# Attention block: PSUM banks redistributed between key scores and row-maximum products, three each, rotated by a shared table

A Trainium2 kernel in raw Bass, reviewed for correctness before it was run.

## The reference

~~~python
import numpy as np
import jax
import jax.numpy as jnp
def _softmax(x, axis=-1):
    return jax.nn.softmax(x, axis=axis)
def _gelu(x):
    return jax.nn.gelu(x, approximate=True)
def _silu(x):
    return jax.nn.silu(x)
def _sigmoid(x):
    return jax.nn.sigmoid(x)
def _layernorm(x, axis=-1, eps=1e-05):
    m = jnp.mean(x, axis=axis, keepdims=True)
    v = jnp.var(x, axis=axis, keepdims=True)
    return (x - m) / jnp.sqrt(v + eps)
def _scatter_add(tgt, idx, src, axis=0):
    return tgt.at[idx].add(src)
def _segment_sum(src, seg, n):
    return jax.ops.segment_sum(src, seg, n)
kernel_name = 'mk_seq_preln_d1_jaxref_r4_537309'
def setup_inputs(seed: int=0):
    np.random.seed(seed)
    _w = jnp.asarray
    def _L0_attn_setup():
        import jax, jax.numpy as jnp
        import numpy as np
        B, T, E, H = (2, 512, 256, 16)
        D = E // H
        key = jax.random.key(seed)
        k = jax.random.split(key, 6)
        return {'x': jax.random.normal(k[0], (B, T, E), dtype=jnp.float32), 'w_att_val': jax.random.normal(k[1], (H, D, D), dtype=jnp.float32) * (6.0 / D) ** 0.5, 'wv_w': jax.random.normal(k[2], (E, E), dtype=jnp.float32) * E ** (-0.5), 'wv_b': jnp.zeros((E,), dtype=jnp.float32), 'out_w': jax.random.normal(k[3], (E, E), dtype=jnp.float32) * E ** (-0.5), 'out_b': jnp.zeros((E,), dtype=jnp.float32)}
    _L0_attn_in = _L0_attn_setup()
    def _L0_ffn_setup():
        import jax, jax.numpy as jnp
        import numpy as np
        BLOCK = 16
        _GRID = jnp.array([0.0, 0.5, 1.0, 1.5, 2.0, 3.0, 4.0, 6.0], dtype=jnp.float32)
        _MID = jnp.array([0.25, 0.75, 1.25, 1.75, 2.5, 3.5, 5.0], dtype=jnp.float32)
        def fp4_quant_dequant(x):
            shape = x.shape
            xb = x.reshape(shape[:-1] + (shape[-1] // BLOCK, BLOCK))
            scale = jnp.max(jnp.abs(xb), axis=-1, keepdims=True) / 6.0
            scale = jnp.maximum(scale, jnp.float32(1e-12))
            xn = xb / scale
            idx = jnp.searchsorted(_MID, jnp.abs(xn))
            q = _GRID[idx] * jnp.sign(xn) * scale
            return q.reshape(shape)
        def fp4_linear(x, w):
            xq = fp4_quant_dequant(x)
            wq = fp4_quant_dequant(w)
            return jnp.einsum('bsk,nk->bsn', xq, wq)
        key = jax.random.key(seed)
        k1, k2, k3, k4 = jax.random.split(key, 4)
        H, I = (256, 704)
        x = jax.random.normal(k1, (4, 1024, H), dtype=jnp.float32)
        w_gate = jax.random.normal(k2, (I, H), dtype=jnp.float32) * 0.02
        w_up = jax.random.normal(k3, (I, H), dtype=jnp.float32) * 0.02
        w_down = jax.random.normal(k4, (H, I), dtype=jnp.float32) * 0.02
        return {'x': x, 'w_gate': w_gate, 'w_up': w_up, 'w_down': w_down}
    _L0_ffn_in = _L0_ffn_setup()
    _d = {'L0_attn_x': _L0_attn_in['x'], 'L0_attn_w_att_val': _L0_attn_in['w_att_val'], 'L0_attn_wv_w': _L0_attn_in['wv_w'], 'L0_attn_wv_b': _L0_attn_in['wv_b'], 'L0_attn_out_w': _L0_attn_in['out_w'], 'L0_attn_out_b': _L0_attn_in['out_b'], 'L0_ffn_w_gate': _L0_ffn_in['w_gate'], 'L0_ffn_w_up': _L0_ffn_in['w_up'], 'L0_ffn_w_down': _L0_ffn_in['w_down']}
    _x0 = _d['L0_attn_x']
    _d['L0_attn_x'] = jax.random.normal(jax.random.fold_in(jax.random.key(seed), 1), (16, 512, 256), dtype=_x0.dtype)
    del _x0
    return _d
def reference(L0_attn_x, L0_attn_w_att_val, L0_attn_wv_w, L0_attn_wv_b, L0_attn_out_w, L0_attn_out_b, L0_ffn_w_gate, L0_ffn_w_up, L0_ffn_w_down):
    def _L0_attn_ref(x, w_att_val, wv_w, wv_b, out_w, out_b):
        import jax, jax.numpy as jnp
        import numpy as np
        B, T, E, H = (2, 512, 256, 16)
        D = E // H
        b, t, e = x.shape
        h, d, _ = w_att_val.shape
        x_h = x.reshape(b, t, h, d).transpose(0, 2, 1, 3)
        xw = jnp.einsum('bhtd,hde->bhte', x_h, w_att_val)
        att = jnp.einsum('bhte,bhse->bhts', xw, x_h) / jnp.sqrt(jnp.asarray(d, x.dtype))
        att = jax.nn.softmax(att, axis=-1)
        vx = x @ wv_w.T + wv_b
        vx = vx.reshape(b, t, h, d).transpose(0, 2, 1, 3)
        o = jnp.einsum('bhts,bhsd->bhtd', att, vx)
        o = o.transpose(0, 2, 1, 3).reshape(b, t, e)
        return o @ out_w.T + out_b
    def _L0_ffn_ref(x, w_gate, w_up, w_down):
        import jax, jax.numpy as jnp
        import numpy as np
        BLOCK = 16
        _GRID = jnp.array([0.0, 0.5, 1.0, 1.5, 2.0, 3.0, 4.0, 6.0], dtype=jnp.float32)
        _MID = jnp.array([0.25, 0.75, 1.25, 1.75, 2.5, 3.5, 5.0], dtype=jnp.float32)
        def fp4_quant_dequant(x):
            shape = x.shape
            xb = x.reshape(shape[:-1] + (shape[-1] // BLOCK, BLOCK))
            scale = jnp.max(jnp.abs(xb), axis=-1, keepdims=True) / 6.0
            scale = jnp.maximum(scale, jnp.float32(1e-12))
            xn = xb / scale
            idx = jnp.searchsorted(_MID, jnp.abs(xn))
            q = _GRID[idx] * jnp.sign(xn) * scale
            return q.reshape(shape)
        def fp4_linear(x, w):
            xq = fp4_quant_dequant(x)
            wq = fp4_quant_dequant(w)
            return jnp.einsum('bsk,nk->bsn', xq, wq)
        gate = fp4_linear(x, w_gate)
        y = fp4_linear(x, w_up)
        h = jax.nn.silu(gate) * y
        return fp4_linear(h, w_down)
    x = L0_attn_x
    x = x + _L0_attn_ref(_layernorm(x, axis=-1), L0_attn_w_att_val, L0_attn_wv_w, L0_attn_wv_b, L0_attn_out_w, L0_attn_out_b)
    x = x + _L0_ffn_ref(_layernorm(x, axis=-1), L0_ffn_w_gate, L0_ffn_w_up, L0_ffn_w_down)
    return x
_drawn_inputs = setup_inputs
def setup_inputs(seed=0):
    import zlib
    import numpy as np
    out = dict(_drawn_inputs(seed))
    spreads = {'L0_attn_wv_b': (0.0, 0.1), 'L0_attn_out_b': (0.0, 0.1)}
    factors = {}
    for name, (base, spread) in spreads.items():
        noise = np.random.default_rng([zlib.crc32(name.encode()), seed]).standard_normal(out[name].shape)
        drawn = base * np.exp(spread * noise) if base else spread * noise
        out[name] = jnp.asarray(drawn.astype(out[name].dtype))
    for name, factor in factors.items():
        out[name] = (out[name] * factor).astype(out[name].dtype)
    return out
~~~

## The kernel before

This version passed the check below.

Parts that the change does not touch are left out, as marked.

~~~python
import concourse.bass as bass
from concourse import mybir
from contextlib import ExitStack
F32 = mybir.dt.float32
F32R = mybir.dt.float32r
U32 = mybir.dt.uint32
I32 = mybir.dt.int32
ALU = mybir.AluOpType
ACT = mybir.ActivationFunctionType
AX = mybir.AxisListType
P = 128
B, T, E = 16, 512, 256
H, D = 16, 16
I = 704
TT = T // P
TILES = B * TT
HALVES = E // P
HH = H // HALVES
QUAD = 4
QUADS = H // QUAD
BLK = 16
VW = 32
KM = 96
KS = KM + 2
FK = [(k * P, min(P, I - k * P)) for k in range((I + P - 1) // P)]
CH = I // 2
EXPONENT = 0x7F800000
ROUND_ADD = (22 << 23) + (1 << 22)
ROUND_MIN = (127 << 23) + ROUND_ADD
SHIFT_MIN = 2.0 ** 22 + 2
TIE_DOWN = 1.0 - 2.0 ** -22
SCALE_MIN = 1e-12
EPS = 1e-5
def spread(ap, n):
    return ap.unsqueeze(2).broadcast_to([ap.shape[0], ap.shape[1], n])
def blocks(ap):
    return ap.rearrange("p (k n) -> p k n", n=BLK)
def fp4_quantize(dve, src, out, work, magnitude, scale, inverse, step, done):
    f = blocks(src)
    if not (isinstance(done, int) and done == 0):
        dve.wait_ge(step, done)
    dve.tensor_reduce(scale, f, AX.X, ALU.max, apply_absolute_value=True).then_inc(step, 1)
# ... lines 43 to 60 left out
    dve.tensor_tensor(blocks(out), blocks(work), spread(scale, BLK), ALU.mult).then_inc(step, 1)
    return done + 9
FP4_STEPS = 9
def wait(eng, semaphore, count):
    if not (isinstance(count, int) and count <= 0):
        eng.wait_ge(semaphore, count)
def rounds(eng, body, first, loop, last):
    for n in range(first, 2 * loop[0]):
        body(n, n % 2)
    with eng.Fori(*loop) as b:
# ... lines 71 to 74 left out
def build(nc, x, w_att, wv_w, wv_b, out_w, out_b, w_gate, w_up, w_down, out):
    def dram(name, shape, dt):
        return nc.dram_tensor(name, shape, dt, kind="Internal").ap()
# ... lines 78 to 82 left out
    with whole:
        def sb(name, shape, dt=F32, ctx=whole):
            return ctx.enter_context(nc.sbuf_tensor(name, shape, dt))
        x_all = sb("x_all", [P, TILES, E])
        ident = sb("ident", [P, P])
        gate_up_T = sb("gate_up_T", [P, HALVES, 2 * I])
        down_T = sb("down_T", [P, len(FK), E])
        out_T = sb("out_T", [P, HALVES, E])
        out_bias = sb("out_bias", [P, E])
# ... lines 92 to 110 left out
def weights_block(nc, ctx, x, w_att, wv_w, wv_b, out_w, out_b, w_gate, w_up, w_down,
                  x_all, ident, minus_half, eps, gate_up_T, down_T, out_T, out_bias,
                  qw_high, qw_low, vw_high, vw_low, v_bias):
    def sb(name, shape, dt=F32):
        return ctx.enter_context(nc.sbuf_tensor(name, shape, dt))
    def sem(name):
        return ctx.enter_context(nc.semaphore(name))
    NGU = 2 * I // P
    SPLIT, REST = I // P, I % P
# ... lines 120 to 130 left out
    bank = [ctx.enter_context(nc.psum_tensor(f"turn{k}", [P, 512], F32)) for k in range(8)]
# ... lines 132 to 144 left out
    VALUE_TURNS = HALVES * HALVES
# ... lines 146 to 148 left out
    for n in range(HALVES):
        for k, (at, width) in enumerate(FK):
            turns.append((dn[:, n, at:at + width], down_T[0:width, k, n * P:(n + 1) * P], 2 * FP4_STEPS, None))
    with nc.Block() as block:
        @block.sync
# ... lines 154 to 186 left out
        def _(act):
# ... lines 188 to 191 left out
            for n, (src, dst, _, _) in enumerate(turns):
                act.wait_ge(turned, n + 1)
                rows = dst.shape[0]
                act.activation(dst, bank[n % 8][0:rows, 0:P], ACT.Copy).then_inc(moved, 1)
        @block.tensor
        def _(pe):
            pe.wait_ge(ident_made, 1)
            for n, (src, dst, steps, other) in enumerate(turns):
                if other is not None:
                    pe.wait_ge(*other)
                if steps:
# ... lines 203 to 205 left out
                rows = dst.shape[0]
                pe.transpose(bank[n % 8][0:rows, 0:P], src, ident[:, :]).then_inc(turned, 1)
        @block.vector
        def _(dve):
# ... lines 210 to 235 left out
def prepare_block(nc, ctx, x_all, ident, minus_half, eps, x_split, q_split, values,
                  qw_high, qw_low, vw_high, vw_low, v_bias):
    def sb(name, shape, dt=F32):
        return ctx.enter_context(nc.sbuf_tensor(name, shape, dt))
    def sem(name):
        return ctx.enter_context(nc.semaphore(name))
    def pair(name, shape, dt=F32):
        return [sb(f"{name}{u}", shape, dt) for u in range(2)]
    stats = pair("stats", [P, TT, 6])
    mean_var = pair("mean_var", [P, TT, 2])
# ... lines 246 to 250 left out
    turn_bank = [[ctx.enter_context(nc.psum_tensor(f"xt{u}{a}", [P, T], F32)) for a in range(HALVES)]
                 for u in range(2)]
    q_bank = [ctx.enter_context(nc.psum_tensor(f"qb{a}", [P, T], F32)) for a in range(HALVES)]
    v_bank = [ctx.enter_context(nc.psum_tensor(f"vb{a}", [P, E], F32)) for a in range(2)]
# ... lines 255 to 262 left out
    ROUNDS = (-3, (1, B // 2 - 2), B)
    def exists(n):
        return not isinstance(n, int) or 0 <= n < B
    def stored(n, u, per_batch):
        return (n - u) * (per_batch * 8) + per_batch * 16
    with nc.Block() as block:
        @block.gpsimd
# ... lines 270 to 282 left out
        def _(dve):
            def low_x(n, u):
                wait(dve, x_stored[u], stored(n - 2, u, 2) if not isinstance(n, int) or n >= 2 else 0)
                for a in range(HALVES):
                    dve.wait_ge(xh_done, HALVES * n + a + 1)
# ... lines 288 to 302 left out
            def low_q(n, u):
                wait(dve, q_stored[u], stored(n - 2, u, 2) if not isinstance(n, int) or n >= 2 else 0)
                for a in range(HALVES):
                    dve.wait_ge(qh_done, HALVES * n + a + 1)
# ... lines 307 to 309 left out
            def take_values(n, u):
                wait(dve, v_stored[u], stored(n - 2, u, 1) if not isinstance(n, int) or n >= 2 else 0)
                for s in range(TT):
                    dve.wait_ge(v_made, TT * n + s + 1)
# ... lines 314 to 318 left out
            def body(n, u):
# ... lines 320 to 327 left out
                if exists(n + 3):
                    if not exists(n + 2):
                        dve.wait_ge(bn_done, TT * (n + 4))
                    mean_variance(1 - u)
# ... lines 332 to 336 left out
        def _(act):
            def body(n, u):
                if exists(n + 1):
                    wait(act, x_stored[1 - u], stored(n - 1, 1 - u, 2) if not isinstance(n, int) or n >= 1 else 0)
                    for a in range(HALVES):
                        act.wait_ge(x_turned, HALVES * (n + 1) + a + 1)
                        act.activation(xh[1 - u][:, a, :], turn_bank[1 - u][a][:, :], ACT.Copy).then_inc(xh_done, 1)
                if exists(n):
                    wait(act, q_stored[u], stored(n - 2, u, 2) if not isinstance(n, int) or n >= 2 else 0)
                    for a in range(HALVES):
                        act.wait_ge(q_made, HALVES * n + a + 1)
# ... lines 348 to 351 left out
        def _(pe):
            def turn(n, u):
                wait(pe, xl_done, HALVES * (n - 1))
                for a in range(HALVES):
                    for s in range(TT):
                        if a == 0:
                            pe.wait_ge(xn_done, TT * n + s + 1)
                        t = pe.transpose(turn_bank[u][a][:, s * P:(s + 1) * P],
                                         xn[u][:, s, a * P:(a + 1) * P], ident[:, :])
                    t.then_inc(x_turned, 1)
            def products(n, u):
                for a in range(HALVES):
                    pe.wait_ge(xl_done, HALVES * n + a + 1)
                    wait(pe, ql_done, HALVES * (n - 1) + a + 1)
                    terms = [(qw_low, xl), (qw_low, xh), (qw_high, xl), (qw_high, xh)]
                    for k, (w, xs) in enumerate(terms):
                        m = pe.matmul(q_bank[a][:, :], w[:, a, :], xs[u][:, a, :],
                                      start=(k == 0), stop=(k == len(terms) - 1))
                    m.then_inc(q_made, 1)
                for s in range(TT):
                    wait(pe, v_done, TT * n + s - 1)
                    terms = [(xs, w, a) for xs, w in ((xl, vw_low), (xl, vw_high), (xh, vw_low), (xh, vw_high))
                             for a in range(HALVES)]
                    for k, (xs, w, a) in enumerate(terms):
                        m = pe.matmul(v_bank[s % 2][:, :], xs[u][:, a, s * P:(s + 1) * P], w[:, a, :],
                                      start=(k == 0), stop=(k == len(terms) - 1))
                    m.then_inc(v_made, 1)
            def body(n, u):
                if exists(n + 1):
                    turn(n + 1, 1 - u)
                if exists(n):
                    products(n, u)
            rounds(pe, body, *ROUNDS)
        @block.sync
        def _(sp):
            def rows(t, n, hl):
                return t[bass.ds(n, 1), :, hl].rearrange("o a d h t -> (d h) (o a) t")
            def body(n, u):
                if exists(n + 1):
                    m, w = n + 1, 1 - u
                    sp.wait_ge(xl_done, HALVES * m + HALVES)
                    sp.dma_start(rows(x_split, m, 0), xh[w][:, :, :].bitcast(F32)).then_inc(x_stored[w], 16)
                    sp.dma_start(rows(x_split, m, 1), xl[w][:, :, :].bitcast(F32)).then_inc(x_stored[w], 16)
                if exists(n):
                    sp.wait_ge(ql_done, HALVES * n + HALVES)
                    sp.dma_start(rows(q_split, n, 0), qh[u][:, :, :].bitcast(F32)).then_inc(q_stored[u], 16)
                    sp.dma_start(rows(q_split, n, 1), ql[u][:, :, :].bitcast(F32)).then_inc(q_stored[u], 16)
                    sp.wait_ge(v_done, TT * n + TT)
                    sp.dma_start(values[bass.ds(n, 1)].rearrange("o s p c -> p (o s) c"), v[u][:, :, :])\
                      .then_inc(v_stored[u], 16)
            rounds(sp, body, *ROUNDS)
            for u in range(2):
                sp.wait_ge(x_stored[u], 32 * (B // 2))
                sp.wait_ge(q_stored[u], 32 * (B // 2))
                sp.wait_ge(v_stored[u], 16 * (B // 2))
def attention_block(nc, ctx, x_all, ident, out_T, out_bias, x_split, q_split, values, max_rows):
    def sb(name, shape, dt=F32):
        return ctx.enter_context(nc.sbuf_tensor(name, shape, dt))
    def pb(name, shape):
        return ctx.enter_context(nc.psum_tensor(name, shape, F32))
    def sem(name):
        return ctx.enter_context(nc.semaphore(name))
    q_stack = [sb(f"q_stack{g}", [P, QUAD, T], F32R) for g in range(QUADS)]
    x_stack = [sb(f"x_stack{g}", [P, QUAD, T], F32R) for g in range(QUADS)]
    v_dense = [sb(f"v_dense{g}", [P, TT, QUAD * D]) for g in range(QUADS)]
    v = [sb(f"v_quad{g}", [P, TT, QUAD, VW]) for g in range(QUADS)]
    probs = [sb(f"probs{j}", [P, QUAD, T]) for j in range(TT)]
    pv_rows = [sb(f"pv_rows{u}", [P, T]) for u in range(2)]
    o_rows = sb("o_rows", [P, TT, E])
    o_T = [sb(f"o_T{a}", [P, T]) for a in range(HALVES)]
    neg_max = [sb(f"neg_max{u}", [P, QUAD * TT]) for u in range(2)]
    max_cols = [sb(f"max_cols{u}", [P, 2 * QUAD * TT]) for u in range(2)]
    max_turned = [sb(f"max_turned{u}", [P, 2 * QUAD * TT]) for u in range(2)]
    recip = sb("recip", [P, TT, QUAD])
    scores = [pb(f"scores{u}", [P, T]) for u in range(2)]
    max_bank = [pb(f"max_bank{s}", [P, T]) for s in range(TT)]
    pv = pb("pv", [P, T])
    misc = pb("misc", [P, T])
    stack_loaded = [sem(f"stack_loaded{g}") for g in range(QUADS)]
    max_loaded = [sem(f"max_loaded{g}") for g in range(QUADS)]
    v_loaded = [sem(f"v_loaded{g}") for g in range(QUADS)]
    STACK = 6 * 16
    zeros_set, ones_set, v_spread = sem("zeros_set"), sem("ones_set"), sem("v_spread")
    bias_added, max_stored = sem("bias_added"), sem("max_stored")
    m_ready, m_used, m_split, m_low, m_turned = (
        sem(n) for n in ("m_ready", "m_used", "m_split", "m_low", "m_turned"))
    s_ready, p_ready, pv_done, pv_saved = (
        sem(n) for n in ("s_ready", "p_ready", "pv_done", "pv_saved"))
    misc_ready, misc_used, recip_done = sem("misc_ready"), sem("misc_used"), sem("recip_done")
    LAST = B * QUADS - 1
    def use(kind, b):
        if isinstance(b, int) and b == 0:
            return {"rows0": 0, "rows1": 1, "rows2": 2}[kind]
        if isinstance(b, int) and b == B:
            order = ("rows3", "turn0", "turn1", "proj0", "proj1")
        else:
            order = ("rows3", "turn0", "turn1", "proj0", "rows0", "proj1", "rows1", "rows2")
        return 8 * b - 5 + order.index(kind)
    IN_STEP = {(0, 2): "rows3", (0, 3): "turn0", (1, 0): "turn1", (1, 1): "proj0",
               (1, 2): "rows0", (1, 3): "proj1", (2, 2): "rows1", (3, 2): "rows2"}
    def stands(kind, first):
        return kind is not None and not (first and kind in ("rows3", "turn0", "turn1", "proj0", "proj1"))
    with nc.Block() as block:
        @block.gpsimd
        def _(pool):
            for g in range(QUADS):
                pool.memset(x_stack[g][96:KS, :, :].bitcast(F32), 1.0).then_inc(ones_set, 1)
            pool.wait_ge(ones_set, QUADS)
            for g in range(QUADS):
                pool.memset(v[g][:, :, :, D:VW], 0.0).then_inc(ones_set, 1)
            pool.wait_ge(ones_set, 2 * QUADS)
            for g in range(QUADS):
                pool.memset(v[g][:, :, :, D:D + 1], 1.0).then_inc(ones_set, 1)
            pool.wait_ge(ones_set, 3 * QUADS)
            def quad(b, g, first):
                i = QUADS * b + g
                pool.wait_ge(v_loaded[g], 16 * (b + 1))
                if not first:
                    pool.wait_ge(pv_done, TT * (i - QUADS) + TT)
                at = x_all[:, bass.ds(i, 1), :].rearrange("p o e -> p (o e)")
                pool.tensor_tensor(at, at, out_bias[:, :], ALU.add).then_inc(bias_added, 1)
                pool.tensor_copy(v[g][:, :, :, 0:D], v_dense[g][:, :, :].rearrange("p s (h d) -> p s h d", d=D))\
                    .then_inc(v_spread, 1)
            for g in range(QUADS):
                quad(0, g, True)
            with pool.Fori(1, B) as b:
                for g in range(QUADS):
                    quad(b, g, False)
        @block.sync
        def _(sp):
            def load_stacks(b, g):
                a, h0 = g * QUAD // HH, g * QUAD % HH
                for k in range(4):
                    src = q_split[bass.ds(b, 1), a, k // 2, :, h0:h0 + QUAD, :]
                    sp.dma_start(q_stack[g][D * k:D * k + D, :, :].bitcast(F32), src.rearrange("o d h t -> (o d) h t"))\
                      .then_inc(stack_loaded[g], 16)
                for k in range(2):
                    src = x_split[bass.ds(b, 1), a, :, :, h0:h0 + QUAD, :]
                    sp.dma_start(x_stack[g][2 * D * k:2 * D * k + 2 * D, :, :].bitcast(F32),
                                 src.rearrange("o l d h t -> (o l d) h t")).then_inc(stack_loaded[g], 16)
            def load_values(b, g):
                src = values[bass.ds(b, 1), :, :, g * QUAD * D:(g + 1) * QUAD * D]
                sp.dma_start(v_dense[g][:, :, :], src.rearrange("o s p c -> p (o s) c")).then_inc(v_loaded[g], 16)
            def load_maxima(i, b, g):
                sp.wait_ge(m_turned, i + 1)
                for r in range(TT):
                    sp.dma_start(max_rows[bass.ds(i, 1), :, r, :].rearrange("o c t -> (o c) t"),
                                 max_turned[g % 2][32 * r:32 * r + 32, :]).then_inc(max_stored, 16)
                sp.wait_ge(max_stored, 16 * TT * (i + 1))
                sp.dma_start(q_stack[g][96:KS, :, :].bitcast(F32),
                             max_rows[bass.ds(i, 1)].rearrange("o (l h s) r t -> (o l) h (s r t)", l=2, h=QUAD))\
                  .then_inc(max_loaded[g], 16)
            def quad(b, g, last):
                i = QUADS * b + g
                if not last:
                    sp.wait_ge(s_ready, QUAD * TT * (i + 1))
                    load_stacks(b + 1, g)
                if not (last and g >= 2):
                    load_maxima(i + 2, b + (g + 2) // QUADS, (g + 2) % QUADS)
                if not last:
                    sp.wait_ge(v_spread, i + 1)
                    load_values(b + 1, g)
            for g in range(QUADS):
                load_stacks(0, g)
                load_values(0, g)
            load_maxima(0, 0, 0)
            load_maxima(1, 0, 1)
            with sp.Fori(0, B - 1) as b:
                for g in range(QUADS):
                    quad(b, g, False)
            for g in range(QUADS):
                quad(B - 1, g, True)
        @block.tensor
        def _(pe):
            def max_scores(i, b, g, h, tiles, start):
                if h == 0 and tiles[0] == 0:
                    pe.wait_ge(stack_loaded[g], STACK * (b + 1))
                for s in tiles:
                    k = QUAD * TT * i + TT * h + s
                    if not (start and h == 0):
                        pe.wait_ge(m_used, k - TT + 1)
                    pe.matmul(max_bank[s][:, :], q_stack[g][0:KM, h, s * P:(s + 1) * P],
                              x_stack[g][0:KM, h, :], start=True, stop=True).then_inc(m_ready, 1)
            def key_scores(i, g, j, h, start):
                if not (start and j == 0 and h < 2):
                    pe.wait_ge(p_ready, QUAD * (TT * i + j) + h - 1)
                pe.matmul(scores[h % 2][:, :], x_stack[g][0:KS, h, j * P:(j + 1) * P],
                          q_stack[g][0:KS, h, :], start=True, stop=True).then_inc(s_ready, 1)
            def weigh_values(i, b, g, j, start):
                pe.wait_ge(p_ready, QUAD * (TT * i + j + 1))
                if j == 0:
                    pe.wait_ge(v_spread, i + 1)
                    if not start:
                        pe.wait_ge(pv_saved, i)
                for h in range(QUAD):
                    m = pe.matmul(pv[VW * h:VW * h + VW, :], v[g][:, j, h, :], probs[j][:, h, :],
                                  start=(j == 0), stop=(j == TT - 1))
                m.then_inc(pv_done, 1)
            def other(kind, b):
                k = use(kind, b)
                if not (isinstance(k, int) and k == 0):
                    pe.wait_ge(misc_used, k)
                if kind[:4] == "rows":
                    g = int(kind[4])
                    pe.wait_ge(pv_saved, QUADS * (b - (g == 3)) + g + 1)
                    for s in range(TT):
                        m = pe.transpose(misc[:, s * P:(s + 1) * P], pv_rows[g % 2][:, s * P:(s + 1) * P],
                                         ident[:, :])
                elif kind[:4] == "turn":
                    a = int(kind[4])
                    for s in range(TT):
                        m = pe.transpose(misc[:, s * P:(s + 1) * P], o_rows[:, s, a * P:(a + 1) * P],
                                         ident[:, :])
                else:
                    for s in range(2):
                        t = 2 * int(kind[4]) + s
                        for a in range(HALVES):
                            m = pe.matmul(misc[:, s * E:(s + 1) * E], o_T[a][:, t * P:(t + 1) * P],
                                          out_T[:, a, :], start=(a == 0), stop=(a == HALVES - 1))
                m.then_inc(misc_ready, 1)
            def quad(b, g, first, last):
                i = QUADS * b + g
                start = first and g == 0
                ahead = not (last and g >= 2)
                ab, ag = b + (g + 2) // QUADS, (g + 2) % QUADS
                for j in range(TT):
                    kind = IN_STEP.get((g, j))
                    if stands(kind, first):
                        other(kind, b)
                    if j == 0:
                        pe.wait_ge(max_loaded[g], 16 * (b + 1))
                    for h in range(QUAD):
                        key_scores(i, g, j, h, start)
                        if ahead:
                            max_scores(i + 2, ab, ag, j, (h,), False)
                    if j > 0:
                        weigh_values(i, b, g, j - 1, start)
                    elif not start:
                        weigh_values(i - 1, b - (g == 0), (g - 1) % QUADS, TT - 1, False)
            for g in range(2):
                pe.wait_ge(zeros_set, 2 * g + 2)
                for h in range(QUAD):
                    max_scores(g, 0, g, h, range(TT), g == 0)
            pe.wait_ge(zeros_set, 2 * QUADS)
            pe.wait_ge(ones_set, 3 * QUADS)
            for g in range(QUADS):
                quad(0, g, True, False)
            with pe.Fori(1, B - 1) as b:
                for g in range(QUADS):
                    quad(b, g, False, False)
            for g in range(QUADS):
                quad(B - 1, g, False, True)
            weigh_values(LAST, B - 1, QUADS - 1, TT - 1, False)
            for kind in ("rows3", "turn0", "turn1", "proj0", "proj1"):
                other(kind, B)
        @block.scalar
        def _(act):
            def exponentials(i, j, start, heads):
                for h in heads:
                    act.wait_ge(s_ready, QUAD * (TT * i + j) + h + 1)
                    if not start and h == 0:
                        act.wait_ge(pv_done, TT * (i - 1) + j + 1)
                    act.activation(probs[j][:, h, :], scores[h % 2][:, :], ACT.Exp).then_inc(p_ready, 1)
            def save(i, g, start):
                act.wait_ge(pv_done, TT * i + TT)
                act.activation(pv_rows[g % 2][:, :], pv[:, :], ACT.Copy).then_inc(pv_saved, 1)
            def turn(kind, b):
                act.wait_ge(misc_ready, use(kind, b) + 1)
                act.activation(o_T[int(kind[4])][:, :], misc[:, :], ACT.Copy).then_inc(misc_used, 1)
            def quad(b, g, first):
                i = QUADS * b + g
                for j in range(TT):
                    exponentials(i, j, first and g == 0, (0, 1))
                    kind = IN_STEP.get((g, j))
                    if stands(kind, first) and kind[:4] == "turn":
                        turn(kind, b)
                    exponentials(i, j, first and g == 0, (2, 3))
                    if j == 0 and not (first and g == 0):
                        save(i - 1, (g - 1) % QUADS, first)
            for g in range(QUADS):
                quad(0, g, True)
            with act.Fori(1, B) as b:
                for g in range(QUADS):
                    quad(b, g, False)
            save(LAST, QUADS - 1, False)
            turn("turn0", B)
            turn("turn1", B)
        @block.vector
        def _(dve):
            def reduce_max(i, g, h, s):
                dve.wait_ge(m_ready, QUAD * TT * i + TT * h + s + 1)
                dve.tensor_reduce(neg_max[g % 2][:, TT * h + s:TT * h + s + 1], max_bank[s][:, :],
                                  AX.X, ALU.max, negate=True).then_inc(m_used, 1)
            def max_part(part, i, g, start):
                u, n = g % 2, QUAD * TT
                if part == 0:
                    dve.wait_ge(m_used, n * (i + 1))
                    if not start:
                        dve.wait_ge(m_turned, i - 1)
                    dve.tensor_copy(max_cols[u][:, 0:n].bitcast(F32R), neg_max[u][:, :]).then_inc(m_split, 1)
                elif part == 1:
                    dve.wait_ge(m_split, i + 1)
                    dve.tensor_tensor(max_cols[u][:, n:2 * n].bitcast(F32R), neg_max[u][:, :],
                                      max_cols[u][:, 0:n], ALU.subtract).then_inc(m_low, 1)
                else:
                    dve.wait_ge(m_low, i + 1)
                    if not start:
                        dve.wait_ge(max_stored, 16 * TT * (i - 1))
                    dve.transpose(max_turned[u][:, :], max_cols[u][:, :]).then_inc(m_turned, 1)
            def other(part, kind, b):
                k = use(kind, b)
                if kind[:4] == "rows":
                    g = int(kind[4])
                    rows = misc[:, :].rearrange("p (s h c) -> p s h c", h=QUAD, c=VW)
                    if part == 0:
                        dve.wait_ge(misc_ready, k + 1)
                        dve.reciprocal(recip[:, :, :], rows[:, :, :, D]).then_inc(recip_done, 1)
                    else:
                        dve.wait_ge(recip_done, QUADS * (b - (g == 3)) + g + 1)
                        dst = o_rows[:, :, g * QUAD * D:(g + 1) * QUAD * D]\
                            .rearrange("p s (h d) -> p s h d", d=D)
                        dve.tensor_tensor(dst, rows[:, :, :, 0:D],
                                          recip[:, :, :].unsqueeze(3).broadcast_to([P, TT, QUAD, D]),
                                          ALU.mult).then_inc(misc_used, 1)
                elif part == 0:
                    dve.wait_ge(misc_ready, k + 1)
                    dve.wait_ge(bias_added, TT * b)
                    at = x_all[:, bass.ds(TT * (b - 1) + 2 * int(kind[4]), 2), :]
                    dve.tensor_tensor(at, misc[:, :].rearrange("p (s e) -> p s e", e=E), at, ALU.add)\
                       .then_inc(misc_used, 1)
            def quad(b, g, first, last):
                i = QUADS * b + g
                ahead = not (last and g >= 2)
                turning = not (last and g == 3)
                for j in range(TT):
                    kind = IN_STEP.get((g, j))
                    for s in range(TT):
                        if ahead:
                            reduce_max(i + 2, g, j, s)
                        if j == 0 and s < 3 and turning:
                            max_part(s, i + 1, (g + 1) % QUADS, first and g == 0)
                        if s < 2 and stands(kind, first) and kind[:4] != "turn":
                            other(s, kind, b)
            for g in range(QUADS):
                for t in (q_stack[g], x_stack[g]):
                    dve.memset(t[64:96, :, :].bitcast(F32), 0.0).then_inc(zeros_set, 1)
            for g in range(2):
                for h in range(QUAD):
                    for s in range(TT):
                        reduce_max(g, g, h, s)
                if g == 0:
                    for part in range(3):
                        max_part(part, g, g, True)
            for g in range(QUADS):
                quad(0, g, True, False)
            with dve.Fori(1, B - 1) as b:
                for g in range(QUADS):
                    quad(b, g, False, False)
            for g in range(QUADS):
                quad(B - 1, g, False, True)
            for kind in ("rows3", "proj0", "proj1"):
                for part in range(2):
                    other(part, kind, B)
def ffn_block(nc, ctx, x_all, ident, minus_half, eps, gate_up_T, down_T, out):
    def sb(name, shape, dt=F32):
        return ctx.enter_context(nc.sbuf_tensor(name, shape, dt))
    def pb(name, shape):
        return ctx.enter_context(nc.psum_tensor(name, shape, F32))
    def sem(name):
        return ctx.enter_context(nc.semaphore(name))
    def pair(name, shape, dt=F32):
        return [sb(f"{name}{u}", shape, dt) for u in range(2)]
    stats, mean_var, rstd = pair("f_stats", [P, 6]), pair("f_mean_var", [P, 2]), pair("f_rstd", [P, 1])
    xn, xq, x_T = pair("f_xn", [P, E]), pair("f_xq", [P, E]), pair("f_x_T", [P, HALVES, P])
    x_units, x_mag, x_level = pair("x_units", [P, E]), pair("x_mag", [P, E]), pair("x_level", [P, E])
    x_scale, x_inverse = pair("x_scale", [P, E // BLK]), pair("x_inverse", [P, E // BLK])
    gate = pair("gate", [P, 2, CH])
    h, hq, h_T = pair("h", [P, I]), pair("hq", [P, I]), pair("h_T", [P, len(FK), P])
    h_units, h_mag, h_level = pair("h_units", [P, I]), pair("h_mag", [P, I]), pair("h_level", [P, I])
    h_scale, h_inverse = pair("h_scale", [P, I // BLK]), pair("h_inverse", [P, I // BLK])
    gu_bank = [pb(f"gu_bank{c}", [P, CH]) for c in range(4)]
    x_bank = pb("x_bank", [P, HALVES, P])
    h_bank = [pb(f"h_bank{k}", [P, 4, P]) for k in range(2)]
    y_bank = pb("y_bank", [P, E])
    f_bn, f_mv, f_base, f_rstd, f_xn = (sem(n) for n in ("f_bn", "f_mv", "f_base", "f_rstd", "f_xn"))
    x_step, x_mag_done, x_quantized = sem("x_step"), sem("x_mag_done"), sem("x_quantized")
# ... lines 738 to 742 left out
    S = 6
    ROUNDS = (-4, (1, TILES // 2 - 2), TILES + 2)
    def exists(n):
        return not isinstance(n, int) or 0 <= n < TILES
    with nc.Block() as block:
        @block.gpsimd
# ... lines 749 to 772 left out
        def _(dve):
# ... lines 774 to 796 left out
            def body(n, u):
# ... lines 798 to 835 left out
                if exists(n - 2):
                    dve.wait_ge(y_made, n - 1)
                    at = x_all[:, bass.ds(n - 2, 1), :].rearrange("p o e -> p (o e)")
                    dve.tensor_tensor(at, y_bank[:, :], at, ALU.add).then_inc(y_added, 1)
                if has_h:
                    shift(n, hs[3], hs[2], hs[4], h_step, h_mag_done)
                if has_x:
                    shift(m, xs[3], xs[2], xs[4], x_step, x_mag_done)
                if has_stats and (has_x or has_h):
                    dve.wait_ge(f_bn, n + 5)
                if has_h:
# ... lines 847 to 849 left out
                if has_stats:
                    if not (has_x or has_h):
                        dve.wait_ge(f_bn, n + 5)
                    dve.bn_aggr(mean_var[u][:, :], stats[u][:, :]).then_inc(f_mv, 1)
            rounds(dve, body, *ROUNDS)
        @block.scalar
        def _(act):
# ... lines 857 to 859 left out
            def body(n, u):
# ... lines 861 to 873 left out
                if exists(n - 1):
                    for k in range(2):
# ... lines 876 to 880 left out
                        a.then_inc(h_moved, 1)
                        if full < len(slices):
                            w = slices[-1][1]
                            act.activation(h_T[1 - u][0:w, 4 * k + full, :], h_bank[k][0:w, full, :],
                                           ACT.Copy).then_inc(h_moved, 1)
            rounds(act, body, *ROUNDS)
        MOVES = 3
        @block.tensor
        def _(pe):
# ... lines 890 to 906 left out
            def turn_h(n, u):
                pe.wait_ge(h_quantized, n + 1)
                for k in range(2):
                    wait(pe, h_moved, MOVES * (n - 1) + (1 if k == 0 else MOVES))
                    for s, (at, width) in enumerate(FK[4 * k:4 * k + 4]):
                        m = pe.transpose(h_bank[k][0:width, s, :], hq[u][:, at:at + width], ident[:, :])
                    m.then_inc(h_turned, 1)
            def down(n, u):
                wait(pe, y_added, n)
                for k, (at, width) in enumerate(FK):
                    if k % 4 == 0:
                        pe.wait_ge(h_moved, MOVES * n + (1 if k == 0 else MOVES))
                    m = pe.matmul(y_bank[:, :], h_T[u][0:width, k, :], down_T[0:width, k, :],
                                  start=(k == 0), stop=(k == len(FK) - 1))
                m.then_inc(y_made, 1)
            def body(n, u):
# ... lines 923 to 938 left out
_INS = ['L0_attn_x', 'L0_attn_w_att_val', 'L0_attn_wv_w', 'L0_attn_wv_b', 'L0_attn_out_w', 'L0_attn_out_b',
        'L0_ffn_w_gate', 'L0_ffn_w_up', 'L0_ffn_w_down']
_OUTS = [((16, 512, 256), 'float32')]
def kernel(**inputs):
# ... lines 943 to 948 left out
    for name in _INS:
        a = _np.ascontiguousarray(inputs[name])
        arrays[f"in_{name}_dram"] = a
        args.append(nc.dram_tensor(f"in_{name}_dram", a.shape, _mybir.dt.from_np(a.dtype), kind="ExternalInput").ap())
    for i, (shape, dtype) in enumerate(_OUTS):
        dt = _mybir.dt.from_np(_np.dtype(dtype))
        args.append(nc.dram_tensor(f"out_{i}_dram", shape, dt, kind="ExternalOutput").ap())
    build(nc, *args)
    r = _run(nc, [arrays], core_ids=[0])
    got = tuple(r.results[0][f"out_{i}_dram"] for i in range(len(_OUTS)))
    return got[0]
~~~

## The change

The attention block kept two banks for the transposed key scores and four for the products whose row maxima are reduced. The change gives each stream three banks, so that TensorE can run further ahead of the exponentials on ScalarE. A 64-entry table, `BANK`, assigns a bank to each product of one batch, and `bank_of` returns that bank with the distance back to its previous use. TensorE's waits use this distance to know when a bank is free again.

~~~diff
--- before.py
+++ after.py
@@ -422,10 +422,10 @@
     neg_max = [sb(f"neg_max{u}", [P, QUAD * TT]) for u in range(2)]
     max_cols = [sb(f"max_cols{u}", [P, 2 * QUAD * TT]) for u in range(2)]
     max_turned = [sb(f"max_turned{u}", [P, 2 * QUAD * TT]) for u in range(2)]
     recip = sb("recip", [P, TT, QUAD])
-    scores = [pb(f"scores{u}", [P, T]) for u in range(2)]
-    max_bank = [pb(f"max_bank{s}", [P, T]) for s in range(TT)]
+    scores = [pb(f"scores{k}", [P, T]) for k in range(3)]
+    max_bank = [pb(f"max_bank{k}", [P, T]) for k in range(3)]
     pv = pb("pv", [P, T])
     misc = pb("misc", [P, T])
     stack_loaded = [sem(f"stack_loaded{g}") for g in range(QUADS)]
     max_loaded = [sem(f"max_loaded{g}") for g in range(QUADS)]
@@ -438,8 +438,14 @@
     s_ready, p_ready, pv_done, pv_saved = (
         sem(n) for n in ("s_ready", "p_ready", "pv_done", "pv_saved"))
     misc_ready, misc_used, recip_done = sem("misc_ready"), sem("misc_used"), sem("recip_done")
     LAST = B * QUADS - 1
+    PRODUCTS = QUADS * QUAD * TT
+    BANK = [0, 1, 2] * (PRODUCTS // 3 - 1) + [0, 1, 2, 1]
+    assert len(BANK) == PRODUCTS
+    def bank_of(g, k):
+        at = QUAD * TT * g + k
+        return BANK[at], next(d for d in range(1, PRODUCTS) if BANK[(at - d) % PRODUCTS] == BANK[at])
     def use(kind, b):
         if isinstance(b, int) and b == 0:
             return {"rows0": 0, "rows1": 1, "rows2": 2}[kind]
         if isinstance(b, int) and b == B:
@@ -526,17 +532,18 @@
             def max_scores(i, b, g, h, tiles, start):
                 if h == 0 and tiles[0] == 0:
                     pe.wait_ge(stack_loaded[g], STACK * (b + 1))
                 for s in tiles:
-                    k = QUAD * TT * i + TT * h + s
-                    if not (start and h == 0):
-                        pe.wait_ge(m_used, k - TT + 1)
-                    pe.matmul(max_bank[s][:, :], q_stack[g][0:KM, h, s * P:(s + 1) * P],
+                    bank, back = bank_of(g, TT * h + s)
+                    if not (start and TT * h + s < 3):
+                        pe.wait_ge(m_used, QUAD * TT * i + TT * h + s - back + 1)
+                    pe.matmul(max_bank[bank][:, :], q_stack[g][0:KM, h, s * P:(s + 1) * P],
                               x_stack[g][0:KM, h, :], start=True, stop=True).then_inc(m_ready, 1)
             def key_scores(i, g, j, h, start):
-                if not (start and j == 0 and h < 2):
-                    pe.wait_ge(p_ready, QUAD * (TT * i + j) + h - 1)
-                pe.matmul(scores[h % 2][:, :], x_stack[g][0:KS, h, j * P:(j + 1) * P],
+                bank, back = bank_of(g, QUAD * j + h)
+                if not (start and j == 0 and h < 3):
+                    pe.wait_ge(p_ready, QUAD * (TT * i + j) + h - back + 1)
+                pe.matmul(scores[bank][:, :], x_stack[g][0:KS, h, j * P:(j + 1) * P],
                           q_stack[g][0:KS, h, :], start=True, stop=True).then_inc(s_ready, 1)
             def weigh_values(i, b, g, j, start):
                 pe.wait_ge(p_ready, QUAD * (TT * i + j + 1))
                 if j == 0:
@@ -605,14 +612,14 @@
             for kind in ("rows3", "turn0", "turn1", "proj0", "proj1"):
                 other(kind, B)
         @block.scalar
         def _(act):
-            def exponentials(i, j, start, heads):
+            def exponentials(i, g, j, start, heads):
                 for h in heads:
                     act.wait_ge(s_ready, QUAD * (TT * i + j) + h + 1)
                     if not start and h == 0:
                         act.wait_ge(pv_done, TT * (i - 1) + j + 1)
-                    act.activation(probs[j][:, h, :], scores[h % 2][:, :], ACT.Exp).then_inc(p_ready, 1)
+                    act.activation(probs[j][:, h, :], scores[bank_of(g, QUAD * j + h)[0]][:, :], ACT.Exp).then_inc(p_ready, 1)
             def save(i, g, start):
                 act.wait_ge(pv_done, TT * i + TT)
                 act.activation(pv_rows[g % 2][:, :], pv[:, :], ACT.Copy).then_inc(pv_saved, 1)
             def turn(kind, b):
@@ -620,13 +627,13 @@
                 act.activation(o_T[int(kind[4])][:, :], misc[:, :], ACT.Copy).then_inc(misc_used, 1)
             def quad(b, g, first):
                 i = QUADS * b + g
                 for j in range(TT):
-                    exponentials(i, j, first and g == 0, (0, 1))
+                    exponentials(i, g, j, first and g == 0, (0, 1))
                     kind = IN_STEP.get((g, j))
                     if stands(kind, first) and kind[:4] == "turn":
                         turn(kind, b)
-                    exponentials(i, j, first and g == 0, (2, 3))
+                    exponentials(i, g, j, first and g == 0, (2, 3))
                     if j == 0 and not (first and g == 0):
                         save(i - 1, (g - 1) % QUADS, first)
             for g in range(QUADS):
                 quad(0, g, True)
@@ -639,9 +646,9 @@
         @block.vector
         def _(dve):
             def reduce_max(i, g, h, s):
                 dve.wait_ge(m_ready, QUAD * TT * i + TT * h + s + 1)
-                dve.tensor_reduce(neg_max[g % 2][:, TT * h + s:TT * h + s + 1], max_bank[s][:, :],
+                dve.tensor_reduce(neg_max[g % 2][:, TT * h + s:TT * h + s + 1], max_bank[bank_of(g, TT * h + s)[0]][:, :],
                                   AX.X, ALU.max, negate=True).then_inc(m_used, 1)
             def max_part(part, i, g, start):
                 u, n = g % 2, QUAD * TT
                 if part == 0:
~~~

## The check

The check is the build for the chip, then a run in the instruction-level simulator with its race detector on. The run must end, and the outputs must be finite and agree with the reference within bounds. The ways it can end:

A. it passes
B. a data race: two accesses to the same memory (SBUF, PSUM or DRAM) that nothing orders, a PSUM bank conflict among them
C. a semaphore race: a wait that different increments can meet, or an increment or clear that is not ordered with a wait and can change what the wait sees
D. deadlock or hang: instructions wait on each other for ever, whether the build finds the cycle, the simulator stops, or the run times out
E. NaN or inf turns up in an output or on the way
F. wrong values: finite, but they differ from the reference by more than the check allows
G. a read of memory that was never written or still holds another tile's data, or an access out of bounds
H. the build refuses the kernel: no space, an operand or instruction that the hardware rules do not allow, or a check of the builder such as low-precision accumulation
I. the chip stops the program with an error

## The review, before the run

**Space and table.** PSUM holds 3 `scores` + 3 `max_bank` + `pv` + `misc` = 8 banks of 2 KiB, which fits. `PRODUCTS` is 64. `BANK` is 20 repeats of 0,1,2 followed by 0,1,2,1, so 64 entries. Distances back are 4 at position 0, 2 at 1, 4 at 2, 2 at 63, and 3 elsewhere. The wrap from one batch to the next is therefore consistent.

**Key scores.** The writer is `key_scores(i, g, j, h, ...)`. The reader is `exponentials(i, g, j, ...)`, with the same `g` and the same position `QUAD * j + h`. The wait `QUAD * (TT * i + j) + h - back + 1` asks for the exponential of that bank's previous user. At the start, h=3 waits for 1. At position 63 it waits for the exponential of 61, and at the next batch's 0 for that of 60. Safe. The skipped waits (`h < 3`) cover only the first use of each bank.

**Maximum products, prologue.** TensorE calls `max_scores(g, 0, g, ...)` and VectorE calls `reduce_max(g, g, h, s)` for g = 0, 1. Both sides use the same `g`, so the banks agree. Product 3 waits for `m_used` 1 and product 16 for 14. Safe.

**Maximum products, steady state.** This is the place that deserves the least trust. TensorE works two quads ahead and passes the advanced quad: `ag = (g + 2) % QUADS`, then `max_scores(i + 2, ab, ag, j, (h,), False)`. VectorE's call is still `reduce_max(i + 2, g, j, s)`, with the current `g`. In the old code `g` served only `neg_max[g % 2]`, and g and g+2 have the same parity; the bank came from `s` alone. Now `reduce_max` takes its bank from `bank_of(g, TT * h + s)`, where g and g+2 are 32 positions apart. As 32 mod 3 is 2, the banks differ.

Quad 0 of batch 0 in numbers:
- Product 32 (i=2, position 32) is written to bank 2. Its reduction waits for `m_ready` 33 and then reads position 0, which is bank 0. That bank still holds product 30.
- Product 33 (position 33) goes to bank 0. Its wait is 32 + 1 - 3 + 1 = 31, which covers only the reductions through product 30.
- Reduction 32 reads bank 0 without waiting for `m_ready` 34, and the write of 33 does not wait for `m_used` 33. Nothing orders them.
- Between the two products TensorE runs only `key_scores`, whose wait on ScalarE's `p_ready` is skipped here. No other semaphore supplies the missing edge.

The overlap is also likely in time. The reduction covers 512 fp32 elements at VectorE's unaccelerated rate, while TensorE needs one more score matmul before it writes bank 0. The Trainium skill, on the page "PSUM — Partial Sum Buffer", says that a TensorE write and a VectorE access to one bank and quadrant at the same time raise a collision.

The other quads mismatch too. For g=1 the product at 48+k lies in bank k mod 3, apart from the last entry, while the reduction reads (k+1) mod 3, the next product's bank. For g=2 and g=3 it reads the bank of the previous product, which product k+2 reuses while waiting only for reduction k-1.

**Values.** A wrong maximum is only a wrong softmax shift applied to numerator and denominator alike, so outputs might stay close to the reference. Every bank read was written in the prologue, so no unwritten bytes or NaN are expected.

**Liveness.** Counts on `m_ready`, `m_used`, `s_ready` and `p_ready` are unchanged, one per product. TensorE's waits always name earlier products, and `misc_ready` for a step is raised before that step's products. No cycle appears. Each of these semaphores keeps its single incrementing engine.

**Build.** Bank indices are Python integers, since `g`, `j`, `h` and `s` are static even inside `Fori`. Shapes and dtypes are unchanged.

Chances: A 3%, B 90%, C 1%, D 1%, E 1%, F 3%, G 0.5%, H 0.3%, I 0.2%.

Forecast: B

## The result

The version failed with a data race.

~~~text
PsumBankConflict: PSUM bank conflict (core 0): DVE READ(max_bank0) and the earlier PE WRITE(max_bank0) both use PSUM bank 3, partitions 0-31, and nothing orders them: the earlier instruction is PE instruction #846 and engine DVE is only synchronized with PE instructions through #844. Two engines may not access one 2048-byte PSUM bank within the same 32-partition quadrant at the same time, reads included and whether or not their bytes overlap (here partitions 0-127 on PE and 0-127 on DVE): the bank is one single-ported RAM per partition and the hardware does not arbitrate. On trn2 the NEFF runs to completion and NRT reports TRAINIUM_NC_ERROR_TYPE_PSUM_COLLISION (NRT_EXEC_COMPLETED_WITH_ERR, code 1004), a colliding read can return corrupted data and a colliding Activation or DVE write is mostly dropped; measured for every pairing of a PE write, an Activation read or write and a DVE read or write in one block, clean across quadrants and across banks. Order the two with a semaphore wait, or put them on different banks. (neuron-cc's scheduler fences such pairs, in a pass concourse does not run; Tile serializes the accesses to each PSUM bank.)
Prior Instruction I-2160 :  PE Matmult wait:S[m_used]>=31 out=[dt.float32@max_bank0_set:[[512, 128], [1, 512]]] in=[dt.float32r@x_stack2_set:[[2048, 96], [1, 512]], dt.float32r@q_stack2_set+128:[[2048, 96], [1, 128]]] start_tensor_calc=True stop_tensor_calc=True tile_size=(128, 128) tile_position=(0, 0)  update:S[m_ready]++1
Current Instruction I-4251 : DVE TensorReduce wait:S[m_ready]>=33 out=[dt.float32@neg_max0_set:[[16, 128], [1, 1]]] in=[dt.float32@max_bank0_set:[[512, 128], [1, 512]]] op=AluOpType.max axis=AxisListType.X negate=True  update:S[m_used]++1
~~~

## The repair

A later version passed the same check. Against the failing version:

~~~diff
--- before.py
+++ after.py
@@ -448,19 +448,19 @@
     def use(kind, b):
         if isinstance(b, int) and b == 0:
             return {"rows0": 0, "rows1": 1, "rows2": 2}[kind]
         if isinstance(b, int) and b == B:
             order = ("rows3", "turn0", "turn1", "proj0", "proj1")
         else:
             order = ("rows3", "turn0", "turn1", "proj0", "rows0", "proj1", "rows1", "rows2")
         return 8 * b - 5 + order.index(kind)
     IN_STEP = {(0, 2): "rows3", (0, 3): "turn0", (1, 0): "turn1", (1, 1): "proj0",
-               (1, 2): "rows0", (1, 3): "proj1", (2, 2): "rows1", (3, 2): "rows2"}
+               (1, 2): "rows0", (2, 0): "proj1", (2, 2): "rows1", (3, 2): "rows2"}
     def stands(kind, first):
         return kind is not None and not (first and kind in ("rows3", "turn0", "turn1", "proj0", "proj1"))
     with nc.Block() as block:
         @block.gpsimd
         def _(pool):
             for g in range(QUADS):
                 pool.memset(x_stack[g][96:KS, :, :].bitcast(F32), 1.0).then_inc(ones_set, 1)
             pool.wait_ge(ones_set, QUADS)
             for g in range(QUADS):
@@ -548,52 +548,53 @@
                 pe.wait_ge(p_ready, QUAD * (TT * i + j + 1))
                 if j == 0:
                     pe.wait_ge(v_spread, i + 1)
                     if not start:
                         pe.wait_ge(pv_saved, i)
                 for h in range(QUAD):
                     m = pe.matmul(pv[VW * h:VW * h + VW, :], v[g][:, j, h, :], probs[j][:, h, :],
                                   start=(j == 0), stop=(j == TT - 1))
                 m.then_inc(pv_done, 1)
-            def other(kind, b):
+            def other(half, kind, b):
                 k = use(kind, b)
-                if not (isinstance(k, int) and k == 0):
+                if half == 0 and not (isinstance(k, int) and k == 0):
                     pe.wait_ge(misc_used, k)
                 if kind[:4] == "rows":
                     g = int(kind[4])
-                    pe.wait_ge(pv_saved, QUADS * (b - (g == 3)) + g + 1)
-                    for s in range(TT):
+                    if half == 0:
+                        pe.wait_ge(pv_saved, QUADS * (b - (g == 3)) + g + 1)
+                    for s in range(2 * half, 2 * half + 2):
                         m = pe.transpose(misc[:, s * P:(s + 1) * P], pv_rows[g % 2][:, s * P:(s + 1) * P],
                                          ident[:, :])
                 elif kind[:4] == "turn":
                     a = int(kind[4])
-                    for s in range(TT):
+                    for s in range(2 * half, 2 * half + 2):
                         m = pe.transpose(misc[:, s * P:(s + 1) * P], o_rows[:, s, a * P:(a + 1) * P],
                                          ident[:, :])
                 else:
-                    for s in range(2):
-                        t = 2 * int(kind[4]) + s
-                        for a in range(HALVES):
-                            m = pe.matmul(misc[:, s * E:(s + 1) * E], o_T[a][:, t * P:(t + 1) * P],
-                                          out_T[:, a, :], start=(a == 0), stop=(a == HALVES - 1))
-                m.then_inc(misc_ready, 1)
+                    t = 2 * int(kind[4]) + half
+                    for a in range(HALVES):
+                        m = pe.matmul(misc[:, half * E:(half + 1) * E], o_T[a][:, t * P:(t + 1) * P],
+                                      out_T[:, a, :], start=(a == 0), stop=(a == HALVES - 1))
+                if half == 1:
+                    m.then_inc(misc_ready, 1)
             def quad(b, g, first, last):
                 i = QUADS * b + g
                 start = first and g == 0
                 ahead = not (last and g >= 2)
                 ab, ag = b + (g + 2) // QUADS, (g + 2) % QUADS
                 for j in range(TT):
                     kind = IN_STEP.get((g, j))
-                    if stands(kind, first):
-                        other(kind, b)
                     if j == 0:
                         pe.wait_ge(max_loaded[g], 16 * (b + 1))
                     for h in range(QUAD):
+                        if h % 2 == 0 and stands(kind, first):
+                            other(h // 2, kind, b)
                         key_scores(i, g, j, h, start)
                         if ahead:
                             max_scores(i + 2, ab, ag, j, (h,), False)
                     if j > 0:
                         weigh_values(i, b, g, j - 1, start)
                     elif not start:
                         weigh_values(i - 1, b - (g == 0), (g - 1) % QUADS, TT - 1, False)
             for g in range(2):
                 pe.wait_ge(zeros_set, 2 * g + 2)
@@ -604,19 +605,20 @@
             for g in range(QUADS):
                 quad(0, g, True, False)
             with pe.Fori(1, B - 1) as b:
                 for g in range(QUADS):
                     quad(b, g, False, False)
             for g in range(QUADS):
                 quad(B - 1, g, False, True)
             weigh_values(LAST, B - 1, QUADS - 1, TT - 1, False)
             for kind in ("rows3", "turn0", "turn1", "proj0", "proj1"):
-                other(kind, B)
+                for half in range(2):
+                    other(half, kind, B)
         @block.scalar
         def _(act):
             def exponentials(i, g, j, start, heads):
                 for h in heads:
                     act.wait_ge(s_ready, QUAD * (TT * i + j) + h + 1)
                     if not start and h == 0:
                         act.wait_ge(pv_done, TT * (i - 1) + j + 1)
                     act.activation(probs[j][:, h, :], scores[bank_of(g, QUAD * j + h)[0]][:, :], ACT.Exp).then_inc(p_ready, 1)
             def save(i, g, start):
@@ -688,19 +690,19 @@
                        .then_inc(misc_used, 1)
             def quad(b, g, first, last):
                 i = QUADS * b + g
                 ahead = not (last and g >= 2)
                 turning = not (last and g == 3)
                 for j in range(TT):
                     kind = IN_STEP.get((g, j))
                     for s in range(TT):
                         if ahead:
-                            reduce_max(i + 2, g, j, s)
+                            reduce_max(i + 2, (g + 2) % QUADS, j, s)
                         if j == 0 and s < 3 and turning:
                             max_part(s, i + 1, (g + 1) % QUADS, first and g == 0)
                         if s < 2 and stands(kind, first) and kind[:4] != "turn":
                             other(s, kind, b)
             for g in range(QUADS):
                 for t in (q_stack[g], x_stack[g]):
                     dve.memset(t[64:96, :, :].bitcast(F32), 0.0).then_inc(zeros_set, 1)
             for g in range(2):
                 for h in range(QUAD):
~~~

## Which parts matter

Each of these was run through the same check:

- only the part of the repair at lines 457 to 457 (from `(1, 2): "rows0", (1, 3): "proj1", (2, 2): "rows1", (3, 2): "rows2"}`) of the failing version: failed with a data race, as before
- the repair without its part at lines 457 to 457 (from `(1, 2): "rows0", (1, 3): "proj1", (2, 2): "rows1", (3, 2): "rows2"}`) of the failing version: passed the check
- the repair without its part at lines 569 to 569 (from `for s in range(TT):`) of the failing version: passed the check
- the repair without its part at lines 591 to 591 (from `key_scores(i, g, j, h, start)`) of the failing version: deadlocked ("DeadlockException: Deadlock detected! / simulate(): machine quiescent with 48 timeline(s) still parked — deadlock: /   core 0 I-2302: parked on DeviceAcquire { device: Engine { engine: PE, component: WAIT_STAGE }, role: OTHER, parts: DeviceParts { mask: 65535, mode: 0 } }")

## Why

**The fault.** The change made the bank of a maximum product depend on the quad. TensorE and VectorE pass different quads for the same product.

- TensorE works two quads ahead and passes the advanced quad: `max_scores(i + 2, ab, ag, j, (h,), False)`, with `ag` equal to `(g + 2) % QUADS`.
- VectorE passes the current quad: `reduce_max(i + 2, g, j, s)`. Its operand is now `max_bank[bank_of(g, TT * h + s)[0]]`.

Before the change VectorE's bank was `max_bank[s]`, and `g` only chose `neg_max[g % 2]`. Since `g` and `g + 2` have the same parity, the unadvanced `g` did no harm.

**The message in numbers.** Take quad 0 of batch 0.

- The VectorE wait `S[m_ready]>=33` and the output `neg_max0` belong to i=2, h=0, s=0, which is product 32.
- TensorE put product 32 at position 32, so in bank 2. VectorE computes `bank_of(0, 0)` and reads `max_bank0`.
- The TensorE write uses `x_stack2` and `q_stack2_set+128`, so i=2, h=0, s=1, which is product 33. `BANK[33]` is 0 and the distance back is 3. Its wait is 32 + 1 - 3 + 1 = 31, as printed.
- Reduction 32 is the 33rd, so the wait for 31 does not cover it. The reduction waits for 33 increments of `m_ready`, and product 33 supplies the 34th.

Neither wait orders the pair. One key score lies between products 32 and 33 in TensorE's code. This agrees with #844, the last instruction VectorE is synchronized with, and #846, the conflicting write.

**The repair.** The curing line is `reduce_max(i + 2, (g + 2) % QUADS, j, s)`. The reduction now reads the bank its product was written to. Its `m_ready` wait covers that write, and the next write to that bank waits for exactly that reduction. This is a cure: the read also gets the right product, where before it could find product 30. `neg_max` is unaffected, because the parity is the same.

**What has nothing to do with it.**

- Moving `proj1` in `IN_STEP`: alone it failed as before, and the repair without it passed.
- Narrowing the `turn` loop at line 569: the repair without it passed.
- Splitting `other` into halves: `IN_STEP` has no entry for (0, 0), so no `other` runs in the step of the reported conflict.

**The deadlocked run.** It leaves out the lines inserted before `key_scores(i, g, j, h, start)`, while the old call `other(kind, b)` stays deleted. TensorE then calls `other` only after all quads, and only `other` raises `misc_ready`.

In code order, VectorE in quad 1 of batch 0, at j=2 and s=0, does reduction 56 and then waits for `misc_ready` 1. `m_used` stands at 57. TensorE's product 60, at j=3, needs 60 - 3 + 1 = 58, and its first `other` lies far behind that product. So VectorE waits for TensorE's later `other`, and TensorE waits for VectorE's later reduction. This is counted from the code; the message names only a parked TensorE instruction. The deadlock comes from half an edit and says nothing about the race.

**Not settled.** The curing line alone, and the repair without it, were not run. The values the faulty version would have produced are also unknown, as the conflict stopped it.

## On a chip

Yes, if the two accesses overlap in time: the Trainium skill's page "PSUM — Partial Sum Buffer" says that a TensorE write and a VectorE read on one bank and quadrant raise `PSUM_COLLISION`, with status 1004 and wrong data for the reader. Even without overlap the code takes the maximum of nearly every product that it reduces two quads ahead from another product's bank; how far that would move the output is not shown.

## The review in hindsight

The review was right in letter and place, and in the arithmetic of its worked case. The deciding step was to set the two calls for the same product side by side: `max_scores(i + 2, ab, ag, ...)` against `reduce_max(i + 2, g, j, s)`. It then noted that `g` and `g + 2` agree in parity but lie 32 positions apart, and 32 mod 3 is 2.

Its worked case predicted the tool's pair exactly: the write of product 33 with wait 31, and reduction 32 reading bank 0 with `m_ready` 33.

There are small inaccuracies away from the decision. For g=1 it calls the bank that is read "the next product's bank"; at k=14 the next product is at position 63, in bank 1, while the reduction reads bank 0. For g=2 and g=3 it says that the reduction "reads the bank of the previous product". At g=2, k=0 the previous product is 63, in bank 1, while the reduction reads bank 2, which holds product 62. At g=3, k=15 both `BANK[31]` and `BANK[63]` are 1, so that bank matches. None of these changes the forecast.

## What to carry to other kernels

When a buffer index gains a new input, list every call on both the writing and the reading engine and check that each passes the same value for the same piece of work. An argument that was harmless because only its parity mattered can become wrong once it feeds a rotation of three. Counts on the semaphores can all be right while the bank is wrong, so compute the bank on both sides for concrete products of each quad in the steady state (here the products at positions 31 and 63 would have agreed by chance), not only in the prologue where the arguments agree.
